# A change to a kernel

A Trainium2 kernel in Tile for eight cores. Each change is traced through the code before it is run; then its result is given, and at the end why.

## The inputs

From the reference program:

~~~python
kernel_name = 'mk_seq_postln_d1_jaxref_r4_92e410'
~~~

The reference program's inputs, by name, type and shape, before any split over the cores:

~~~text
L0_attn_inputs: bfloat16 [4, 2048, 256]
L0_attn_Wq: bfloat16 [256, 256]
L0_attn_bq: bfloat16 [256]
L0_attn_Wk: bfloat16 [256, 256]
L0_attn_bk: bfloat16 [256]
L0_attn_Wv: bfloat16 [256, 256]
L0_attn_bv: bfloat16 [256]
L0_attn_Wo: bfloat16 [256, 256]
L0_attn_bo: bfloat16 [256]
L0_ffn_w_gate: bfloat16 [704, 256]
L0_ffn_w_up: bfloat16 [704, 256]
L0_ffn_w_down: bfloat16 [256, 704]
~~~

## The kernel

This version passes the check below.

~~~python
import numpy as np
import ml_dtypes
import concourse.bass as bass
from concourse import mybir
from concourse.masks import make_identity
BF = mybir.dt.bfloat16
F32 = mybir.dt.float32
I32 = mybir.dt.int32
I16 = mybir.dt.int16
AF = mybir.ActivationFunctionType
OP = mybir.AluOpType
AX = mybir.AxisListType
D = 256
S = 2048
NH = 16
HD = 16
NF = 704
NKB = 16
QTOK = 1024
CHUNKS = [4, 2, 1, 1]
TIE = 1.0 + 2.0 ** -21
def input_shard_spec():
    return {"L0_attn_inputs": (("core_a", "core_b"), None, None)}
def _split3(v):
    hi = float(np.float32(ml_dtypes.bfloat16(v)))
    mid = float(np.float32(ml_dtypes.bfloat16(v - hi)))
    lo = float(np.float32(ml_dtypes.bfloat16(v - hi - mid)))
    return hi, mid, lo
def kernel(tc, ins, outs):
    nc = tc.nc
    x_d = ins["L0_attn_inputs"]
    out_d = outs[0]
    pid = nc.partition_id()
    half = pid % 2
    with tc.sbuf_pool(name="const", bufs=1) as cp, \
            tc.sbuf_pool(name="work", bufs=2) as wp, \
            tc.sbuf_pool(name="work1", bufs=1) as w1, \
            tc.sbuf_pool(name="pexp", bufs=3) as pp:
        ident = cp.tile([128, 128], BF, name="ident")
        make_identity(nc, ident[:])
        x_sb = cp.tile([128, 16, D], BF, name="x_sb")
        xr = x_d[0, :, :].rearrange("(t p) d -> p t d", p=128)
        w_raw = {nm: cp.tile([128, 2, D], BF, name="r" + nm) for nm in ("Wk", "Wq", "Wv", "Wo")}
        brow = cp.tile([1, 4, D], BF, name="brow")
        def ld_w(eng, nm):
            eng.dma_start(out=w_raw[nm][:], in_=ins["L0_attn_" + nm][:, :].rearrange("(k p) n -> p k n", p=128))
        def ld_x(eng, i):
            eng.dma_start(out=x_sb[:, 4 * i:4 * i + 4, :], in_=xr[:, 4 * i:4 * i + 4, :])
        ld_x(nc.sync, 0)
        ld_w(nc.scalar, "Wk")
        ld_x(nc.sync, 1)
        ld_w(nc.scalar, "Wq")
        ld_x(nc.sync, 2)
        ld_x(nc.scalar, 3)
        for i, nm in enumerate(("bq", "bk", "bv", "bo")):
            (nc.sync if i % 2 else nc.scalar).dma_start(out=brow[:, i, :], in_=ins["L0_attn_" + nm][:].rearrange("(o n) -> o n", o=1))
        ld_w(nc.sync, "Wv")
        ld_w(nc.sync, "Wo")
        xres = cp.tile([128, 8, D], BF, name="xres")
        nc.sync.dma_start(out=xres[:], in_=x_d[0, bass.ds(half * QTOK, QTOK), :].rearrange("(t p) d -> p t d", p=128))
        wg_raw = cp.tile([128, 6, D], BF, name="wg_raw")
        wu_raw = cp.tile([128, 6, D], BF, name="wu_raw")
        wd_raw = cp.tile([128, 2, NF], BF, name="wd_raw")
        for t, nm in ((wg_raw, "L0_ffn_w_gate"), (wu_raw, "L0_ffn_w_up")):
            nc.sync.dma_start(out=t[:, 0:5, :], in_=ins[nm][0:640, :].rearrange("(t p) d -> p t d", p=128))
            nc.sync.dma_start(out=t[0:64, 5, :], in_=ins[nm][640:704, :])
        nc.sync.dma_start(out=wd_raw[:], in_=ins["L0_ffn_w_down"][:, :].rearrange("(t p) d -> p t d", p=128))
        U32 = mybir.dt.uint32
        pos = cp.tile([128, S], BF, name="pos")
        biasK = cp.tile([128, NH, 32], BF, name="biasK")
        biasQ = cp.tile([128, NH, 32], BF, name="biasQ")
        wkp = cp.tile([128, 2, NH, 32], BF, name="wkp")
        wqp = cp.tile([128, 2, NH, 32], BF, name="wqp")
        bvz = cp.tile([128, 2, D], BF, name="bvz")
        ones1 = cp.tile([128, 128], BF, name="ones1")
        zer = cp.tile([128, 512], BF, name="zer")
        vA = cp.tile([128, NKB, NH, 32], BF, name="vA")
        two = cp.tile([1, 8], I32, name="two")
        nc.vector.memset(pos[:], 0.0)
        nc.vector.memset(wkp[:], 0.0)
        nc.vector.memset(pos[0:1, :].bitcast(U32), 0x3F803F80)
        nc.vector.memset(biasK[:], 0.0)
        nc.vector.memset(biasK[32:33, :, 16:19], 1.0)
        nc.vector.memset(biasK[64:65, :, 19:22], 1.0)
        nc.vector.memset(wqp[:], 0.0)
        nc.vector.memset(biasQ[:], 0.0)
        nc.gpsimd.iota(two[:], [[-1, 8]], base=127, channel_multiplier=0)
        nc.gpsimd.iota(pos[32:33, :], [[128, 16], [0, 128]], base=-1920, channel_multiplier=0,
                       allow_small_or_imprecise_dtypes=True)
        nc.gpsimd.iota(pos[64:65, :], [[0, 16], [1, 128]], base=-127, channel_multiplier=0,
                       allow_small_or_imprecise_dtypes=True)
        nc.gpsimd.memset(ones1[:], 0.0)
        nc.gpsimd.memset(ones1[0:1, :], 1.0)
        nc.gpsimd.memset(bvz[:], 0.0)
        nc.gpsimd.memset(zer[:], 0.0)
        nc.gpsimd.memset(vA[:, :, :, 16:32], 0.0)
        nc.gpsimd.memset(vA[:, :, :, 16], 1.0)
        nc.vector.tensor_scalar(two[:], two[:], 23, None, OP.logical_shift_left)
        p2b = two[:].bitcast(F32).unsqueeze(2).to_broadcast([1, 8, 2])
        bq_v = biasQ[0:1].rearrange("p (m e) j -> p m e j", e=2)
        for j, c in enumerate(_split3(2.0 ** -0.5)):
            nc.vector.tensor_scalar(bq_v[:, :, 0, 16 + j:20 + j:3], p2b, c, None, OP.mult)
        nc.vector.tensor_scalar(bq_v[:, :, 1, 16:20:3], p2b, 0.5, None, OP.mult)
        hv = lambda ap: ap.rearrange("p (h d) -> p h d", d=HD)
        for k in range(2):
            nc.vector.tensor_copy(wkp[:, k, :, 0:16], hv(w_raw["Wk"][:, k, :]))
        for k in range(2):
            nc.vector.tensor_scalar(wqp[:, k, :, 0:16], hv(w_raw["Wq"][:, k, :]), 0.25, None, OP.mult)
        nc.vector.tensor_scalar(biasQ[0:1, :, 0:16], hv(brow[:, 0, :]), 0.25, None, OP.mult)
        nc.vector.tensor_copy(biasK[0:1, :, 0:16], hv(brow[:, 1, :]))
        nc.vector.tensor_copy(bvz[0:1, :, :], brow[:, 2:4, :])
        xT = cp.tile([128, 2, S], BF, name="xT")
        kT = cp.tile([128, 4, S], BF, name="kT")
        qT = cp.tile([128, 4, QTOK], BF, name="qT")
        def evac(i, out, in_):
            if i % 2 == 0:
                nc.vector.tensor_copy(out, in_)
            else:
                nc.scalar.copy(out, in_)
        ofs = nc.tensor.partition_id() % 2 * QTOK
        def k_unit(pool, Q, n, ei, tag):
            ps = pool.tile([128, 512], F32, name="kps", tag=tag)
            lw = wkp[:].rearrange("p k (q h) j -> p k q (h j)", q=4)
            lb = biasK[:].rearrange("p (q h) j -> p q (h j)", q=4)
            for k in range(2):
                nc.tensor.matmul(ps[:], lw[:, k, Q, :], xT[:, k, 512 * n:512 * n + 512], start=(k == 0), stop=False)
            nc.tensor.matmul(ps[:], lb[:, Q, :], pos[:, 512 * n:512 * n + 512], start=False, stop=True)
            evac(ei, kT[:, Q, 512 * n:512 * n + 512], ps[:])
        def q_unit(pool, Q, n, ei, tag):
            ps = pool.tile([128, 512], F32, name="qps", tag=tag)
            lw = wqp[:].rearrange("p k (q h) j -> p k q (h j)", q=4)
            lb = biasQ[:].rearrange("p (q h) j -> p q (h j)", q=4)
            for k in range(2):
                nc.tensor.matmul(ps[:], lw[:, k, Q, :], xT[:, k, bass.ds(ofs + 512 * n, 512)], start=(k == 0), stop=False)
            nc.tensor.matmul(ps[:], lb[:, Q, :], pos[:, 0:512], start=False, stop=True)
            evac(ei, qT[:, Q, 512 * n:512 * n + 512], ps[:])
        def v_unit(pool, n, ei, tag):
            ps = pool.tile([128, 2, D], F32, name="vps", tag=tag)
            for j in range(2):
                kb = 2 * n + j
                for k in range(2):
                    nc.tensor.matmul(ps[:, j, :], xT[:, k, 128 * kb:128 * kb + 128], w_raw["Wv"][:, k, :], start=(k == 0), stop=False)
                nc.tensor.matmul(ps[:, j, :], ones1[:], bvz[:, 0, :], start=False, stop=True)
            evac(ei, vA[:, 2 * n:2 * n + 2, :, 0:16], ps[:].rearrange("p t (h d) -> p t h d", d=HD))
        with tc.psum_pool(name="pro", bufs=8) as pro:
            for n in range(4):
                tp = pro.tile([128, 2, 512], BF, name="tp", tag="pro")
                for k in range(2):
                    for t in range(4):
                        nc.tensor.transpose(tp[:, k, 128 * t:128 * t + 128], x_sb[:, 4 * n + t, 128 * k:128 * k + 128], ident[:])
                evac(n, xT[:, :, 512 * n:512 * n + 512], tp[:])
                if n == 0:
                    k_unit(pro, 0, 0, 1, "pro")
            q_unit(pro, 0, 0, 0, "pro")
            k_unit(pro, 0, 1, 1, "pro")
        def quant(src, dst, F, exact, np_=128):
            G = F // 16
            dt, it = (F32, I32) if exact else (BF, I16)
            v3 = lambda ap: ap.rearrange("p (g e) -> p g e", e=16)
            am = wp.tile([128, 88], F32, name="am", tag="am")
            rc = wp.tile([128, 88], F32, name="rc", tag="rc")
            one, half_ = F * 1.04 + 65, F * 0.52 + 65
            fast = half_ if exact else F * 0.26 + 65
            yield ("d", one)
            nc.vector.tensor_reduce(am[0:np_, 0:G], v3(src), AX.X, OP.max, apply_absolute_value=True)
            yield ("d", 100)
            nc.vector.tensor_scalar(am[0:np_, 0:G], am[0:np_, 0:G], TIE / 6.0, TIE * 1e-12, OP.mult, OP.max)
            yield ("d", 100 + 6 * G)
            nc.vector.reciprocal(rc[0:np_, 0:G], am[0:np_, 0:G])
            bc = lambda t: t[0:np_, 0:G].unsqueeze(2).to_broadcast([np_, G, 16])
            if exact:
                xn = w1.tile([128, NF], dt, name="xn", tag="xnf")
                cc = w1.tile([128, NF], dt, name="cc", tag="ccf")
            else:
                xn = wp.tile([128, 2 * NF], dt, name="xn", tag="xnb")
                cc = wp.tile([128, 2 * NF], dt, name="cc", tag="ccb")
            xa, ca = xn[0:np_, 0:F], cc[0:np_, 0:F]
            yield ("d", one)
            nc.vector.tensor_tensor(v3(xa), v3(src), bc(rc), OP.mult)
            yield ("d", fast)
            nc.vector.tensor_scalar(ca.bitcast(it), xa.bitcast(it), 0x7F800000 if exact else 0x7F80, None, OP.bitwise_and)
            yield ("d", fast)
            nc.vector.tensor_scalar(ca, ca, 1.0, 1.5 * 2.0 ** 22 if exact else 96.0, OP.max, OP.mult)
            yield ("d", one if exact else half_)
            nc.vector.tensor_tensor(xa, xa, ca, OP.add)
            yield ("d", one if exact else half_)
            nc.vector.tensor_tensor(xa, xa, ca, OP.subtract)
            yield ("d", one)
            nc.vector.tensor_tensor(v3(dst), v3(xa), bc(am), OP.mult)
        wgT = cp.tile([128, 2, NF], BF, name="wgT")
        wuT = cp.tile([128, 2, NF], BF, name="wuT")
        wdT = cp.tile([128, 6, D], BF, name="wdT")
        l_all = cp.tile([128, 128], F32, name="l_all")
        res = cp.tile([128, 8, D], BF, name="res")
        out_v = out_d[:, :, :].rearrange("b s d -> (b s) d").rearrange("(r t p) d -> p r t d", p=128, t=8)
        STEP = 1120.0
        class Thread:
            def __init__(self, gen, now):
                self.gen, self.wake, self.req, self.dve, self.live = gen, now, None, None, True
        class Sched:
            LIM = 900.0
            def __init__(self):
                self.now = 0
                self.dve = 0.0
                self.free = [0, 0]
                self.threads = []
                self.last = None
                self.left = 0
                self.drain = False
            def cost(self, ns):
                self.dve = max(self.dve, self.now * STEP + 300) + ns
            def done_in(self):
                return max(1, int(np.ceil((self.dve + 300 - self.now * STEP) / STEP)))
            def release(self, *tags):
                for t in tags:
                    self.free[int(t[1])] = self.now + (0 if self.drain else self.done_in())
            def spawn(self, gen, front=False):
                th = Thread(gen, self.now)
                if front:
                    self.threads.insert(0, th)
                else:
                    self.threads.append(th)
            def turn(self, th):
                send = None
                if th.dve is not None:
                    if self.dve - self.now * STEP > self.LIM and not self.drain:
                        return False
                    self.cost(th.dve + (0 if self.last is not th else 125))
                    self.last = th
                else:
                    if th.wake > self.now and not self.drain:
                        return False
                    if th.req is not None and th.req[0]:
                        nb, pe = th.req
                        got = [i for i in range(2) if self.free[i] <= self.now][:nb]
                        if len(got) < nb or pe > self.left:
                            return False
                        self.left -= pe
                        for i in got:
                            self.free[i] = 10 ** 9
                        send = [f"m{i}" for i in got]
                try:
                    nxt = th.gen.send(send)
                except StopIteration:
                    th.live = False
                    return True
                if nxt[0] == "d":
                    th.dve, th.req = nxt[1], None
                else:
                    th.dve, th.req, th.wake = None, (nxt[1], nxt[3]), self.now + nxt[0]
                return True
            def step(self, budget):
                self.left = budget
                moved = True
                while moved:
                    moved = False
                    for th in list(self.threads):
                        if th.live and self.turn(th):
                            moved = True
                            if self.drain and th.req is not None and not th.req[0]:
                                pass
                    self.threads = [t for t in self.threads if t.live]
                    if self.drain:
                        break
                self.now += 1
        sc = Sched()
        with tc.psum_pool(name="sps", bufs=1, reuse_waits="tile") as sps, \
                tc.psum_pool(name="pvp", bufs=1, reuse_waits="tile") as pvp, \
                tc.psum_pool(name="mps", bufs=1, reuse_waits="tile") as mps, \
                tc.manual_schedule(engines={mybir.EngineType.PE, mybir.EngineType.Activation}):
            def proj():
                items = []
                for n in range(8):
                    items.append((3 * n - 4, lambda tg, n=n: v_unit(mps, n, 0, tg)))
                items.append((4, lambda tg: k_unit(mps, 0, 2, 0, tg)))
                items.append((10, lambda tg: k_unit(mps, 0, 3, 0, tg)))
                for Q in range(1, 4):
                    g0 = 25 * Q - 11
                    items.append((g0, lambda tg, Q=Q: q_unit(mps, Q, 0, 0, tg)))
                    for n in range(4):
                        items.append((g0 + 1 + 5 * n, lambda tg, Q=Q, n=n: k_unit(mps, Q, n, 0, tg)))
                for Q in range(4):
                    items.append((76 + 2 * Q, lambda tg, Q=Q: q_unit(mps, Q, 1, 0, tg)))
                items.sort(key=lambda a: a[0])
                for g, f in items:
                    (tg,) = yield (max(0, g - sc.now), 1, 1, 700)
                    f(tg)
                    sc.cost(620)
                    sc.release(tg)
            def weights():
                yield (16, 0, 0, 0)
                for raw, dst in ((wg_raw, wgT), (wu_raw, wuT)):
                    for i in range(3):
                        parts = ((2 * i, 2, 128),) if i < 2 else ((4, 1, 128), (5, 1, 64))
                        for t0, n, np_ in parts:
                            qd = wp.tile([128, 2, D], BF, name="wq8", tag="wq8")
                            yield from quant(raw[0:np_, t0:t0 + n, :].rearrange("p t d -> p (t d)"),
                                             qd[0:np_, 0:n, :].rearrange("p t d -> p (t d)"), n * D, True, np_)
                            (tg,) = yield (sc.done_in(), 1, 1, 400)
                            tp = mps.tile([128, 2, 2, 128], BF, name="wtp", tag=tg)
                            for t in range(n):
                                for k in range(2):
                                    nc.tensor.transpose(tp[:, k, t, 0:np_], qd[0:np_, t, 128 * k:128 * k + 128], ident[0:np_, 0:np_])
                            w = 128 * (n - 1) + np_
                            nc.vector.tensor_copy(dst[:, :, 128 * t0:128 * t0 + w],
                                                  tp[:].rearrange("p k t c -> p k (t c)")[:, :, 0:w])
                            sc.cost(600)
                            sc.release(tg)
                            yield (1, 0, 0, 0)
                for t in range(2):
                    qd = w1.tile([128, NF], BF, name="wq9", tag="wq9")
                    yield from quant(wd_raw[:, t, :], qd[:], NF, True)
                    (tg,) = yield (sc.done_in(), 1, 1, 500)
                    tp = mps.tile([128, 6, 128], BF, name="wtp2", tag=tg)
                    for k in range(6):
                        c = 128 if k < 5 else 64
                        nc.tensor.transpose(tp[0:c, k, :], qd[:, 128 * k:128 * k + c], ident[:])
                    nc.vector.tensor_copy(wdT[:, 0:5, 128 * t:128 * t + 128], tp[:, 0:5, :])
                    nc.vector.tensor_copy(wdT[0:64, 5, 128 * t:128 * t + 128], tp[0:64, 5, :])
                    sc.cost(900)
                    sc.release(tg)
                    yield (1, 0, 0, 0)
            ctx_tiles = {}
            fin = {}
            def finalize(qt0, nq, Q, cu):
                ctx = ctx_tiles[qt0]
                (tg,) = yield (sc.done_in(), 1, 1, 350)
                tp = mps.tile([128, nq, 4, 32], BF, name="ftp", tag=tg)
                for t in range(nq):
                    nc.tensor.transpose(tp[:, t].rearrange("p g d -> p (g d)"), cu[:, 128 * t:128 * t + 128], ident[:])
                ls = l_all[:, 16 * qt0 + Q * 4 * nq:16 * qt0 + (Q + 1) * 4 * nq].rearrange("p (t g) -> p t g", g=4)
                nc.vector.tensor_copy(ls, tp[:, :, :, 16])
                rl = wp.tile([128, 4, 4], F32, name="rl", tag="rl")
                nc.vector.reciprocal(rl[:, 0:nq], ls)
                nc.vector.tensor_tensor(ctx[:, :, 64 * Q:64 * Q + 64].rearrange("p t (g d) -> p t g d", d=16),
                                        tp[:, :, :, 0:16], rl[:, 0:nq].unsqueeze(3).to_broadcast([128, nq, 4, 16]), OP.mult)
                sc.cost(500 + 75 * nq)
                sc.release(tg)
                fin[qt0] += 1
            def attention(qt0, nq):
                W = 128 * nq
                kpb = 512 // W
                ctx_tiles[qt0] = cp.tile([128, nq, D], BF, name="ctx", tag=f"ctx{qt0}")
                fin[qt0] = 0
                banks = [(Q, jb, g) for Q in range(4) for jb in range(NKB // kpb) for g in range(4)]
                groups = []
                i = 0
                while i < len(banks):
                    n = 3 if len(groups) % 2 == 0 else 2
                    groups.append(banks[i:i + n])
                    i += n
                pend = []
                cur = {}
                def pv_bank(bank, P, s):
                    Q, jb, g = bank
                    if Q not in cur:
                        cur[Q] = pvp.tile([128, W], F32, name="pv", tag="pv")
                    pv = cur[Q]
                    for j in range(kpb):
                        kb = jb * kpb + j
                        nc.tensor.matmul(pv[32 * g:32 * g + 32, :], vA[:, kb, 4 * Q + g, :], P[:, s, j * W:(j + 1) * W],
                                         start=(kb == 0), stop=(kb == NKB - 1), skip_group_check=True)
                    if jb == NKB // kpb - 1 and g == 3:
                        cu = wp.tile([128, 512], BF, name="cu", tag="cu")
                        nc.vector.tensor_copy(cu[:, 0:W], pv[:])
                        sc.cost(W * 1.05 + 200)
                        sc.spawn(finalize(qt0, nq, Q, cu), front=True)
                        return True
                    return False
                def warm(b):
                    g = b[0][2]
                    nc.tensor.matmul(cur[b[0][0]][32 * g:32 * g + 32, :], zer[:, 0:32], zer[:, 0:W],
                                     start=False, stop=False, skip_group_check=True)
                for gi, grp in enumerate(groups):
                    sz = 3 if gi % 2 == 0 else 2
                    sp = sps.tile([128, sz, 512], F32, name="sp", tag=f"s{sz}")
                    for s, (Q, jb, g) in enumerate(grp):
                        for j in range(kpb):
                            kb = jb * kpb + j
                            nc.tensor.matmul(sp[:, s, j * W:(j + 1) * W], kT[32 * g:32 * g + 32, Q, 128 * kb:128 * kb + 128],
                                             qT[32 * g:32 * g + 32, Q, 128 * qt0:128 * qt0 + W], start=True, stop=True)
                    P = pp.tile([128, sz, 512], BF, name="P", tag=f"P{sz}")
                    n = len(grp)
                    nc.scalar.activation(P[:, 0:n, :], sp[:, 0:n, :], AF.Exp)
                    if gi % 2 == 0 and gi > 0:
                        stop = False
                        while pend and pend[0][3] <= gi - 2 and not stop:
                            b = pend.pop(0)
                            stop = pv_bank(*b[:3])
                        if not stop and b[0][0] in cur:
                            warm(b)
                    sc.step(1100 if gi % 2 == 1 else 400)
                    pend += [(b, P, s, gi) for s, b in enumerate(grp)]
                for a in pend:
                    pv_bank(*a[:3])
            def rsqrt(var, out, n):
                a = wp.tile([128, 4], F32, name="nwa", tag="nwa")
                b = wp.tile([128, 4], F32, name="nwb", tag="nwb")
                a, b = a[:, 0:n], b[:, 0:n]
                yield ("d", 70)
                nc.vector.tensor_scalar(a, var, 1e-5, None, OP.add)
                yield ("d", 70)
                nc.vector.tensor_scalar(b.bitcast(I32), a.bitcast(I32), 1, None, OP.logical_shift_right)
                yield ("d", 70)
                nc.vector.tensor_scalar(out.bitcast(I32), b.bitcast(I32), -1.0, float(0x5F3759DF), OP.mult, OP.add)
                for _ in range(3):
                    yield ("d", 70)
                    nc.vector.tensor_tensor(b, out, out, OP.mult)
                    yield ("d", 70)
                    nc.vector.scalar_tensor_tensor(b, b, -0.5, a, OP.mult, OP.mult)
                    yield ("d", 70)
                    nc.vector.scalar_tensor_tensor(out, b, 1.5, out, OP.add, OP.mult)
            def ln_stats(mv, t, src):
                st = wp.tile([128, 6], F32, name="st", tag="st")
                yield ("d", 335)
                nc.vector.bn_stats(st[:], src)
                yield ("d", 75)
                nc.vector.bn_aggr(mv[:, t, :], st[:])
            def ln_apply(mv, src, dst, n):
                rs = wp.tile([128, 2], F32, name="rs", tag="rs")
                yield from rsqrt(mv[:, 0:n, 1], rs[:, 0:n], n)
                for t in range(n):
                    yield ("d", 200)
                    nc.vector.tensor_scalar(dst[t], src[t], mv[:, t, 0:1], rs[:, t:t + 1], OP.subtract, OP.mult)
            active = [0]
            def unit(qt0, nq, t0, n):
                while active[0] >= 2:
                    yield (1, 0, 0, 0)
                active[0] += 1
                ctx = ctx_tiles[qt0]
                fl = lambda a: a.rearrange("p t d -> p (t d)")
                xs = wp.tile([128, 2, D], F32, name="xs", tag="xs")
                x1 = wp.tile([128, 2, D], F32, name="x1", tag="x1")
                ys = wp.tile([128, 2, D], F32, name="ys", tag="ys")
                mv = wp.tile([128, 2, 2], F32, name="mv", tag="mv")
                mv2 = wp.tile([128, 2, 2], F32, name="mv2", tag="mv2")
                (tg,) = yield (sc.done_in(), 1, 1, 120 * n + 110)
                tp = mps.tile([128, 2, 2, 128], BF, name="ctp", tag=tg)
                for t in range(n):
                    for k in range(2):
                        nc.tensor.transpose(tp[:, t, k, :], ctx[:, t0 + t, 128 * k:128 * k + 128], ident[:])
                cT = wp.tile([128, 2, 2, 128], BF, name="cT", tag="cT")
                nc.vector.tensor_copy(cT[:, 0:n], tp[:, 0:n])
                sc.cost(300 * n)
                sc.release(tg)
                (tg,) = yield (sc.done_in(), 1, 1, 330 * n + 100)
                ps = mps.tile([128, 2, D], F32, name="ops", tag=tg)
                for t in range(n):
                    for k in range(2):
                        nc.tensor.matmul(ps[:, t], cT[:, t, k, :], w_raw["Wo"][:, k, :], start=(k == 0), stop=False)
                    nc.tensor.matmul(ps[:, t], ones1[:], bvz[:, 1, :], start=False, stop=True)
                nc.vector.tensor_tensor(xs[:, 0:n], ps[:, 0:n], xres[:, qt0 + t0:qt0 + t0 + n, :], OP.add)
                sc.cost(300 * n + 150)
                sc.release(tg)
                for t in range(n):
                    yield from ln_stats(mv, t, xs[:, t, :])
                yield from ln_apply(mv, [xs[:, t, :] for t in range(n)], [x1[:, t, :] for t in range(n)], n)
                xq = wp.tile([128, 2, D], BF, name="xq", tag="xq")
                yield from quant(fl(x1[:, 0:n]), fl(xq[:, 0:n]), n * D, False)
                (tg,) = yield (sc.done_in(), 1, 1, 120 * n + 110)
                tp = mps.tile([128, 2, 2, 128], BF, name="xtp", tag=tg)
                for t in range(n):
                    for k in range(2):
                        nc.tensor.transpose(tp[:, t, k, :], xq[:, t, 128 * k:128 * k + 128], ident[:])
                xqT = wp.tile([128, 2, 2, 128], BF, name="xqT", tag="xqT")
                nc.vector.tensor_copy(xqT[:, 0:n], tp[:, 0:n])
                sc.cost(300 * n)
                sc.release(tg)
                hh = wp.tile([128, 2, NF], BF, name="hh", tag="hh")
                d = sc.done_in()
                for t in range(n):
                    for c in range(2):
                        ta, tb = yield (d, 2, 3, 700)
                        d = 1
                        cs = slice(352 * c, 352 * c + 352)
                        gp = mps.tile([128, 352], F32, name="gp", tag=ta)
                        up = mps.tile([128, 352], F32, name="up", tag=tb)
                        for k in range(2):
                            nc.tensor.matmul(gp[:], xqT[:, t, k, :], wgT[:, k, cs], start=(k == 0), stop=(k == 1))
                        for k in range(2):
                            nc.tensor.matmul(up[:], xqT[:, t, k, :], wuT[:, k, cs], start=(k == 0), stop=(k == 1))
                        th = wp.tile([128, 352], F32, name="th", tag="th")
                        nc.scalar.activation(th[:], gp[:], AF.Tanh, scale=0.5)
                        yield (1, 0, 0, 0)
                        sg = wp.tile([128, 352], F32, name="sg", tag="sg")
                        nc.vector.scalar_tensor_tensor(sg[:], th[:], 1.0, gp[:], OP.add, OP.mult)
                        nc.vector.scalar_tensor_tensor(hh[:, t, cs], sg[:], 0.5, up[:], OP.mult, OP.mult)
                        sc.cost(1100)
                        sc.release(ta, tb)
                hq = wp.tile([128, 2, NF], BF, name="hq", tag="hq")
                yield from quant(fl(hh[:, 0:n]), fl(hq[:, 0:n]), n * NF, False)
                d = sc.done_in()
                hT = wp.tile([128, 2, 6, 128], BF, name="hT", tag="hT")
                for t in range(n):
                    (tg,) = yield (d, 1, 1, 450)
                    d = 1
                    tp = mps.tile([128, 6, 128], BF, name="htp", tag=tg)
                    for k in range(6):
                        c = 128 if k < 5 else 64
                        nc.tensor.transpose(tp[0:c, k, :], hq[:, t, 128 * k:128 * k + c], ident[:])
                    nc.vector.tensor_copy(hT[:, t, 0:5, :], tp[:, 0:5, :])
                    nc.vector.tensor_copy(hT[0:64, t, 5, :], tp[0:64, 5, :])
                    sc.cost(700)
                    sc.release(tg)
                d = sc.done_in()
                for t in range(n):
                    (tg,) = yield (d, 1, 1, 700)
                    d = 1
                    ps = mps.tile([128, D], F32, name="dps", tag=tg)
                    for k in range(6):
                        c = 128 if k < 5 else 64
                        nc.tensor.matmul(ps[:], hT[0:c, t, k, :], wdT[0:c, k, :], start=(k == 0), stop=(k == 5))
                    nc.vector.tensor_tensor(ys[:, t, :], ps[:], x1[:, t, :], OP.add)
                    sc.cost(450)
                    sc.release(tg)
                    yield from ln_stats(mv2, t, ys[:, t, :])
                yield from ln_apply(mv2, [ys[:, t, :] for t in range(n)], [res[:, qt0 + t0 + t, :] for t in range(n)], n)
                active[0] -= 1
                send(qt0 + t0, n)
            def post(qt0, nq):
                while fin[qt0] < 4:
                    yield (1, 0, 0, 0)
                for t0 in range(0, nq, 2):
                    sc.spawn(unit(qt0, nq, t0, min(2, nq - t0)))
            def send(qt0, nq):
                ev = wp.tile([128, 8, 2 * D], BF, name="ev", tag="ev")[:, :, 0:nq * D]
                mine = res[:, qt0:qt0 + nq, :].rearrange("p t d -> p (t d)")
                with tc.collective(replica_groups=[list(range(8))], shared_outs=[ev], sems=1) as cc:
                    (recv,) = cc.sems
                    inc = cc.remote_dma_broadcast_einops(ev, mine, remote_sem=recv, repeat="R p f -> S p R f")
                    cc.wait_inc(recv, inc, acquire=[ev])
                for t in range(nq):
                    nc.sync.dma_start(out=out_v[:, :, qt0 + t, :], in_=ev[:, :, t * D:(t + 1) * D])
            sc.spawn(proj())
            sc.spawn(weights())
            q0 = 0
            for ci, nq in enumerate(CHUNKS):
                attention(q0, nq)
                sc.spawn(post(q0, nq))
                q0 += nq
            sc.drain = True
            sc.free = [0, 0]
            while sc.threads:
                sc.step(10 ** 6)
~~~

## The check

Each version is built for the chip and then run in the instruction-level simulator with its race detector on. The run must end, and the outputs must be finite and agree with the reference within bounds. A version can fail by a data race, a semaphore race, a deadlock, NaN or inf, wrong values, a read of memory that it has not written, or a refusal by the build. The simulator fills memory that was never written with NaN and refuses most reads of bytes that still belong to an earlier tile. Tile gives a tile its slot at its first write; tiles of one tag take their slots in the order in which the code first writes them, while other ready work may be reordered; a deadlock over slots is found when the kernel is built.

## Change 1, to the kernel above

~~~diff
--- before.py
+++ after.py
@@ -194,6 +194,7 @@
         res = cp.tile([128, 8, D], BF, name="res")
         out_v = out_d[:, :, :].rearrange("b s d -> (b s) d").rearrange("(r t p) d -> p r t d", p=128, t=8)
         STEP = 1120.0
+        FILL = 640
         class Thread:
             def __init__(self, gen, now):
                 self.gen, self.wake, self.req, self.dve, self.live = gen, now, None, None, True
@@ -367,10 +368,13 @@
                         sc.spawn(finalize(qt0, nq, Q, cu), front=True)
                         return True
                     return False
-                def warm(b):
-                    g = b[0][2]
-                    nc.tensor.matmul(cur[b[0][0]][32 * g:32 * g + 32, :], zer[:, 0:32], zer[:, 0:W],
-                                     start=False, stop=False, skip_group_check=True)
+                def warm(used):
+                    if not cur or state["closed"]:
+                        return
+                    pv = cur[max(cur)]
+                    for _ in range(int((FILL - used) / (110 + 0.2 * W) + 0.5)):
+                        nc.tensor.matmul(pv[:], zer[:, 0:128], zer[:, 0:W], start=False, stop=False, skip_group_check=True)
+                state = {"closed": True}
                 for gi, grp in enumerate(groups):
                     sz = 3 if gi % 2 == 0 else 2
                     sp = sps.tile([128, sz, 512], F32, name="sp", tag=f"s{sz}")
@@ -387,9 +391,10 @@
                         while pend and pend[0][3] <= gi - 2 and not stop:
                             b = pend.pop(0)
                             stop = pv_bank(*b[:3])
-                        if not stop and b[0][0] in cur:
-                            warm(b)
+                        state["closed"] = stop
                     sc.step(1100 if gi % 2 == 1 else 400)
+                    if gi % 2 == 1:
+                        warm(1100 - sc.left)
                     pend += [(b, P, s, gi) for s, b in enumerate(grp)]
                 for a in pend:
                     pv_bank(*a[:3])
~~~

### Trace

1. Hunks in order.
 - Hunk 1 adds the Python constant `FILL = 640`.
 - Hunk 2 replaces `warm(b)`, one matmul into quadrant `32 * g` of the pv tile, by `warm(used)`: zero or more matmuls into `pv[:]`, all 128 partitions, with `zer[:, 0:128]` stationary and `zer[:, 0:W]` moving. It adds the dict `state`, initially closed.
 - Hunk 3 drops the call at even `gi`, records `state["closed"] = stop`, and calls `warm(1100 - sc.left)` after `sc.step` at odd `gi`.
 - Touched: the single bank of tag `pv`, and `zer`. No pool, tag or semaphore is new.

2. Operands. `zer` is [128, 512] BF, written whole by `nc.gpsimd.memset(zer[:], 0.0)`. The stationary slice is 128x128 and the moving slice is 128xW with W at most 512. The output is fp32 [128, W], at most 2048 bytes, one bank. Names: `state` is assigned before the `gi` loop, so before any call; `sc.left` is set by `self.left = budget` in `step`, and `FILL` is in the enclosing scope. The count is `int(...)`, and a negative result gives an empty `range`. The operands and names are legal.

3. Can `warm` hit a pv tile that has already been copied out? The copy `nc.vector.tensor_copy(cu[:, 0:W], pv[:])` is issued only when `pv_bank` returns True, and that ends the while loop with `stop` True. Then `closed` is True and the next odd `gi` returns at once.
 - Chunk 0 (W=512, kpb=1, 64 banks per Q): `gi=2` pops 3 banks and each later even `gi` pops 5, so 63 are done at `gi=26`. At `gi=28` the 64th stops the loop and `gi=29` skips warming.
 - At `gi=30` the 4 leftovers and 5 more are popped, so `cur[1]` exists and `max(cur)` is 1.
 - At every even `gi >= 2`, `pend` holds a group numbered `gi-2` or lower, so `closed` cannot become False without a pop into the newest Q.
 - The trailing `for a in pend` loop calls no warm, and the next `attention` has its own `cur` and `state`.
 No warm matmul follows the copy of its own tile.

4. Do the extra adds change sums? In a quadrant whose group has started, the columns' written bits are set by `start=(kb == 0)`, so a matmul without start adds zero. Groups whose `stop` has passed are also only added to with zero; the Trainium skill's PSUM page states that the last flag has no observable effect. `start=False` clears no bits. The values in started quadrants stay as they were.

5. Can `pv[:]` cover a quadrant whose group has not started? After a stop the next pop brings at least 5 banks: 9 for chunk 0's first transition, and 6 for chunk 1's first (cumulative 3, 8, ..., 28, then 32 stops with 1 left over). The order has g innermost, so all four quadrants start. At `gi=2`, however, only group 0 is popped: three banks, g=0, 1, 2. Quadrant 3 is unstarted when `gi=3` warms. This needs following per chunk.

6. Chunk 0, `gi=3`. `proj` wants 700 per item. At now=0 the budget is 400, so nothing is granted. At now=1 the first `v_unit` runs and leaves 400, too little for the second. At now=3 the second runs: bank m1 is free, and m0 is due at `1 + done_in() = 3`. `weights` sleeps until 16. So `used` is 700 and the count is `int((640-700)/212.4 + 0.5) = int(0.217) = 0`. No warm is issued there. At `gi=4` five more banks start quadrant 3. The never-started case does not arise in chunk 0.

7. Chunk 1, `gi=3`. Chunk 0 has 103 groups, so now starts at 103. The last `finalize` is due near now=105 with 350, which fits the 400 budget of `gi=2`. `proj` items end near 82. At now=106 `post` may spawn units, but their first request waits at least one step. `used` is therefore probably 0, and the count is `int(640/161.2 + 0.5) = 4`. Four matmuls then write quadrant 3 before its start. Chunks 2 and 3 may do the same.

8. What lies in that quadrant? The slot of tag `pv` (bufs=1) last held chunk 0's Q=3 sums, columns 0 to 511, finite, bits set. By the Trainium skill's PSUM page, a start matmul clears bits only in the quadrants it writes, so g=0, 1, 2 leave quadrant 3's bits set. The warm matmul adds zero to old finite data. At `gi=4` the bank (Q=0, jb=0, g=3) runs with `start=True`: it clears and overwrites columns 0 to 127, and its j=1 matmul for columns 128 to 255 finds the bits cleared.

9. That last point needs care, because with kpb=2 the code has `start=(kb == 0)` and both j write the same `pv[32 * g:32 * g + 32, :]`, W columns wide; P supplies the j-th slice. Step 8's column split is wrong: j=0 overwrites all 256 columns and j=1 adds to all of them. The result is the same: nothing of the stale data or of the warm zeros survives the start, since PE writes land in program order and PE is manually scheduled.

10. Is the add in step 8 a refused read of an earlier tile's bytes? No operand reads them: PE has no PSUM read port, and the accumulation happens at the destination under the written bits. The consumer `tensor_copy(cu, pv)` comes after all four groups. A simulator that counted an accumulate as a tile read would refuse here; the printed lines do not show it doing so. This remains the one doubt.

11. Ordering against the old tile's reader. The new pv tile's first write is g=0's matmul at `gi=2`, which has to wait for the former tile's `cu` copy through the slot; the warm matmuls follow it on the same engine. They precede the new tile's own `cu` copy, which reads the whole tile and so depends on them too. No other engine writes the bank. All contraction rows are used in both the 32-column and 128-column matmuls, so there is no clash between row tiles. No new wait forms a cycle, because PE order places the warm matmuls between accesses to a live tile.

12. Removed call: the old warm at even `gi` carried only zero adds, and no value depended on it. `sc.step` is untouched by the move, so the thread schedule is the same.

13. Weighing. The riskiest new access is the full-height add into unstarted quadrant 3 at `gi=3` of chunks 1 to 3; it is closed by `start=(kb == 0)` on g=3's first bank, before `tensor_copy(cu[:, 0:W], pv[:])`. Should it fail, the likeliest form is a refused stale read. The forecast is a pass.

Verdict before the run: it passes the check (chance of passing: 66 in 100).

### Result

The version read memory that it had not written, or went out of bounds.

~~~text
concourse.bass_interp.WorkerFailure: Worker process crashed during simulation: 1 (exit code 1), 2 (exit code 1), 3 (exit code 1), 4 (exit code 1), 5 (exit code 1), 6 (exit code 1), 7 (exit code 1), 8 (exit code 1)
Worker 1 raised RuntimeError: Attempt to read data for psum tensor pv_1548 (id: 159) accessed memory that's potentially conflicting with
- pv_1236 (line 358, id: 126)
(The other workers' errors are in this exception's `raised`, and on stderr.)
~~~

## Trying a fix

Step 10's doubt is the fault, at step 7's access: `pv_1548` is likely chunk 1's first tile, `pv_1236` (line 358) the slot's previous one. A repair must withhold full-height warming until all four quadrants have started; the last popped bank shows that, for every chunk.

~~~diff
--- before.py
+++ after.py
@@ -392,5 +392,5 @@
                             b = pend.pop(0)
                             stop = pv_bank(*b[:3])
-                        state["closed"] = stop
+                        state["closed"] = stop or (b[1] == 0 and b[2] < 3)
                     sc.step(1100 if gi % 2 == 1 else 400)
                     if gi % 2 == 1:
~~~

After the three pops at `gi=2`, `b` is (0, 0, 2), so `gi=3` issues no warm in any chunk. Later pops after a transition number at least five and pass g=3, so every warmed quadrant has been written by its own tile across all W columns. Slots and the thread schedule stay unchanged. The remaining risk is a simulator objection to the full-height zero adds themselves, which seems small. Chance of passing: 92 in 100.

The patched version read memory that it had not written, or went out of bounds.

~~~text
concourse.bass_interp.WorkerFailure: Worker process crashed during simulation: 1 (exit code 1), 2 (exit code 1), 3 (exit code 1), 4 (exit code 1), 5 (exit code 1), 6 (exit code 1), 7 (exit code 1), 8 (exit code 1)
Worker 1 raised RuntimeError: Attempt to read data for psum tensor pv_1548 (id: 159) accessed memory that's potentially conflicting with
- pv_1236 (line 358, id: 126)
(The other workers' errors are in this exception's `raised`, and on stderr.)
~~~

### A second try, on top of the first

The first patch fell short: the same `pv_1548` still meets `pv_1236` with the `gi=3` warm of chunk 1 gone. Counting PSUM tiles from zero (7 prologue, 106 `sp`, 29 projection, 10 weight, 3 `ftp`, 4 `pv`) gives id 159 to chunk 1's first pv tile, 256 columns wide; id 126 is likely chunk 0's Q=3 tile, 512 wide. The passing kernel made the same 32-row writes and the same final copy, so the new full-height access `pv[:]` remains: likely it leaves a 128 by 512 record that quadrant writes of 256 columns do not displace, or reads across such a record. A repair can supply zero adds with the footprint already accepted. Quadrant 0 is the first started in every tile, so one place suffices.

~~~diff
--- before.py
+++ after.py
@@ -374,5 +374,5 @@
                     pv = cur[max(cur)]
                     for _ in range(int((FILL - used) / (110 + 0.2 * W) + 0.5)):
-                        nc.tensor.matmul(pv[:], zer[:, 0:128], zer[:, 0:W], start=False, stop=False, skip_group_check=True)
+                        nc.tensor.matmul(pv[0:32, :], zer[:, 0:32], zer[:, 0:W], start=False, stop=False, skip_group_check=True)
                 state = {"closed": True}
                 for gi, grp in enumerate(groups):
~~~

Every PE access to a pv tile again covers one 32-partition quadrant, as in the passing kernel, and quadrant 0 belongs to the current tile before any warm runs. The adds are zero, and the copy still follows them. The count from `FILL` and the place after `sc.step` stay. The remaining risk is that the footprint explanation rests on inference; yet no full-height PE access is left to refuse. Chance of passing: 85 in 100.

The patched version passed the check.

The pass confirms quadrant-0 warming (not run on a chip) and cures the fault, giving up the full-height `pv[:]` fill. "`b` is (0, 0, 2)" is false: `b` is `(bank, P, s, gi)`. So "`gi=3` issues no warm", "every warmed quadrant has been written by its own tile" and "warm of chunk 1 gone" are false: `b[1] == 0` compares the tile `P` with 0, and `b[2]` is the slot `s`, so the condition never tests the bank. The 128 by 512 record was a guess about the simulator. The first try's condition would have had to read `b[0][1] == 0 and b[0][2] < 3`.

## Why change 1 failed

The refused access is a new `warm` matmul. With `start=False` it accumulates, and the simulator counts that as a read of the PSUM destination. The rule comes from the stated check, a refused read of an earlier tile's bytes.

At chunk 1's `gi=3`, `pv[:]` takes in quadrant 3. Only g=0, 1, 2 have run in the new tile, so those bytes still belong to the tile before it. The first patch left this access in place, hence the same message. The failure therefore gives no evidence about record shapes or about full height as such.

In the passing kernel `warm(b)` touched only `32 * g` of a bank just popped. The last patch touches only quadrant 0, which the tile's first bank starts.

By the code and the PSUM page a chip would not be harmed: zeros meet old finite sums, and g=3's `start=True` matmul overwrites them before the `cu` copy (not run).

The trace in hindsight. Step 10 went wrong. Steps 5, 7 and 8 had found the access, but step 10 set it aside with "No operand reads them: PE has no PSUM read port". That reasoned from the chip's ports, while the verdict belonged to the simulator. The PSUM page says that a matmul without the first flag adds to the old element where the bit is set. Such an add depends on the old bytes, so it should have been taken as a read of an unwritten quadrant.

Step 13 then closed the risk with the later `start=(kb == 0)`, which protects the value but comes after the refused access. Step 8's column split was also wrong, as step 9 corrected. The counts recheck: 0 for chunk 0, and 4 for chunk 1 with `used` 0.

The first try had the right cause but indexed `b` as if it were the bank. When the identical message returned, `pend += [(b, P, s, gi) ...]` should have been reread before a new cause was sought.

To carry over. For every matmul with `start=False`, check all the quadrants and columns of its output, even when it adds only zeros. Where a written bit is still set it adds to the old element, so count it as a read there: the present tile must already have written those bytes.
